# A change to a kernel

A Trainium2 kernel in raw Bass. Each change is traced through the code before it is run; then its result is given, and at the end why.

## The inputs

From the reference program:

~~~python
kernel_name = 'mk_flamingo_gated_d2_seqx_r4_698d0b'
~~~

The reference program's inputs, by name, type and shape:

~~~text
x: float32 [32, 112, 256]
ctx_768: float32 [32, 375, 192]
g_xattn: float32 [2]
g_ffn: float32 [2]
L0_xattn_Wq: float32 [256, 256]
L0_xattn_Wk: float32 [256, 192]
L0_xattn_Wv: float32 [256, 192]
L0_xattn_Wo: float32 [256, 256]
L0_xattn_bo: float32 [256]
L0_ffn_W: float32 [256, 256]
L0_ffn_b: float32 [256]
L0_ffn_lora_down: float32 [4, 100]
L0_ffn_lora_up: float32 [50, 4]
L0_ffn_down_aux: float32 [100, 256]
L0_ffn_up_aux: float32 [256, 50]
L1_xattn_Wq: float32 [256, 256]
L1_xattn_bq: float32 [256]
L1_xattn_Wk: float32 [192, 256]
L1_xattn_bk: float32 [256]
L1_xattn_Wv: float32 [192, 256]
L1_xattn_bv: float32 [256]
L1_ffn_W_qkv: float32 [256, 768]
L1_ffn_b_qkv: float32 [768]
L1_ffn_W_gate: float32 [256, 8]
L1_ffn_b_gate: float32 [8]
L1_ffn_W_experts: float32 [8, 256, 256]
L1_ffn_b_experts: float32 [8, 256]
~~~

## The kernel

This version passes the check below. Parts that the changes do not touch are left out, as marked.

~~~python
from contextlib import ExitStack
import concourse.bass as bass
from concourse import mybir
F32 = mybir.dt.float32
F16 = mybir.dt.float16
U32 = mybir.dt.uint32
ALU = mybir.AluOpType
ACT = mybir.ActivationFunctionType
AX = mybir.AxisListType
P = 128
SX = 16.0
SW = 256.0
SP = 1024.0
SZ = 4.0
EPS = 1e-5
DMA = 16
PEEL = 4
class Chain:
    def __init__(self, sem, steps, by=1):
        self.sem, self.steps, self.by = sem, steps.split(), by
    def after(self, step, b):
        return b * (self.by * len(self.steps)) + self.by * (self.steps.index(step) + 1)
def past(b):
    return not (isinstance(b, int) and b < 0)
def flamingo_kernel(nc, x, ctx_dup, consts, gates, bias_rows, w_lin, lora_downT, down_aux, lora_upT, up_auxT,
                    w_l1qT, w_l1kT, b_l1q, w_qk, w_vg, b_stack, w_exp, b_exp, out):
    NB, LQ, D = x.shape
    _, LKP, NKC, DUP = ctx_dup.shape
    LK = LKP * NKC
    KD = D // P
    H0, HD0 = 4, D // 4
    H1, HD1 = 16, D // 16
    E = w_exp.shape[2]
    NG = 4
    HG = H1 // NG
    with ExitStack() as ctx:
        def sb(name, shape, dt=F32):
            return ctx.enter_context(nc.sbuf_tensor(name, shape, dt))
        def pair(name, shape):
            return sb(name + "_hi", shape, F16), sb(name + "_lo", shape, F16)
        def chain(name, steps, by=1):
            return Chain(ctx.enter_context(nc.semaphore(name)), steps, by)
        def sem(name):
            return ctx.enter_context(nc.semaphore(name))
        bank = [ctx.enter_context(nc.psum_tensor(f"bank{n}", [P, 512], F32)) for n in range(8)]
# ... lines 46 to 54 left out
        gsc = sb("gsc", [LQ, 6])
# ... lines 56 to 70 left out
        wqk_hi, wqk_lo = pair("wqks", [P, KD, NQK])
        wvg_hi, wvg_lo = pair("wvgs", [P, KD, NVG])
# ... lines 73 to 76 left out
        b_A = stack[:, 0:D + 1]
        b_qk = stack[:, D + 1:D + 1 + NQK]
        b_vg = stack[:, D + 1 + NQK:NST]
# ... lines 80 to 87 stand in the diff
        def kvT0_lo(g): return kv[g][:, LK:2 * LK]
        def kvT1(g): return kv[g][:, 2 * LK:3 * LK]
        def kvn(g, part):
            o = 3 * LK + part * NKC * DUP
            return kv[g][0:LKP, o:o + NKC * DUP].rearrange("p (c d) -> p c d", c=NKC)
        k_hi, k_lo = pair("k", [P, KD, LK])
        v_hi, v_lo = pair("v", [LKP, NKC, H0, HD0 + 1])
        xin, xg = sb("xin", [LQ, D]), sb("xg", [LQ, D])
        x1, x1g = sb("x1", [LQ, D]), sb("x1g", [LQ, D])
        x2, x2g = sb("x2", [LQ, D]), sb("x2g", [LQ, D])
        x3, acc, xout = sb("x3", [LQ, D]), sb("acc", [LQ, D]), sb("xout", [LQ, D])
# ... lines 99 to 111 stand in the diff
        qc = sb("qc", [LQ, 1])
        mx1, mm1, nb1, rs1 = (sb(n, [LQ, 1]) for n in ("mx1", "mm1", "nb1", "rs1"))
        rr1, gr1 = sb("rr1", [LQ, 1]), sb("gr1", [LQ, 1])
        p1 = sb("p1", [LQ, LK])
        p1T_hi, p1T_lo = pair("p1T", [LKP, NKC, LQ])
        z_hi, z_lo = sb("z_hi", [P, KD, LQ], F16), sb("z_lo", [P, LQ], F16)
        q2_hi, q2_lo = pair("q2", [P, KD, LQ])
        k2_hi, k2_lo = pair("k2", [P, KD, 2, LQ])
        v2_hi, v2_lo = pair("v2", [LQ, H1, HD1 + 1])
        mg, ng, eg, sg = sb("mg", [LQ, 1]), sb("ng", [LQ, 1]), sb("eg", [LQ, E]), sb("sg", [LQ, 1])
        top, topi, topf = sb("top", [LQ, 8]), sb("topi", [LQ, 8], U32), sb("topf", [LQ, 2])
        pick0, pick1, comb = sb("pick0", [LQ, E]), sb("pick1", [LQ, E]), sb("comb", [LQ, E])
# ... lines 124 to 131 stand in the diff
            return 8 * c + [0, 1, 4, 5][r] + 2 * g
        loads = [sem(n) for n in ("consts_loaded", "linear_loaded", "lora_loaded", "layer1_loaded", "ffn1_loaded",
                                  "experts_loaded")]
        prep, prep_pe, prep_act, prep_pool = sem("prep_dve"), sem("prep_pe"), sem("prep_act"), sem("prep_pool")
        ctx_in = chain("ctx_in", "c", DMA)
        x_in = chain("x_in", "x", DMA)
        copyAB = chain("copyAB", "c", DMA)
        copyBC = chain("copyBC", "c", DMA)
        stored = chain("stored", "c", DMA)
        kvT = [chain(f"kvT{n}", "ps hi lo") for n in range(2)]
# ... lines 142 to 148 stand in the diff
        sc0 = [chain(f"sc0_{h}", "ps max negmax exp") for h in range(H0)]
        pt0 = [chain(f"pt0_{h}", "ps hi lo") for h in range(H0)]
        pv0 = chain("pv0", "ps recip norm")
        oTs = chain("oTs", "ps hi lo")
        wo_s = chain("wo_s", "ps x1")
        f0_s = chain("f0_s", "ps x2")
        qps = chain("qps", "ps hi lo c")
        sc1 = chain("sc1", "ps max max_c bias exp")
        rr1_s = chain("rr1_s", "recip gated")
        pt1 = chain("pt1", "ps hi lo")
        zs = chain("zs", "ps hi lo stack")
# ... lines 160 to 168 stand in the diff
        cb_s = chain("cb_s", "ps sum")
        fin = chain("fin", "sum")
        block = ctx.enter_context(nc.Block())
# ... lines 172 to 187 left out
                    sp.wait_ge(kvT[1].sem, kvT[1].after("ps", b - 1))
                if past(b - 1):
                    sp.wait_ge(kvn_split.sem, kvn_split.after("scaled", b - 1))
# ... lines 191 to 193 left out
                    sp.wait_ge(xg_s.sem, xg_s.after("sum", b - 1))
                if past(b - 1):
                    sp.wait_ge(ln[0].sem, ln[0].after("xn", b - 1))
# ... lines 197 to 214 left out
                        sp.wait_ge(zs.sem, zs.after("ps", b - 1))
# ... lines 216 to 218 left out
                    sp.wait_ge(kvT[1].sem, kvT[1].after("lo", a))
                    sp.wait_ge(kvn_split.sem, kvn_split.after("lo", a))
# ... lines 221 to 224 left out
                    sp.wait_ge(fin.sem, fin.after("sum", d))
# ... lines 226 to 237 left out
        def _(pe):
            mm = pe.matmul
            def group(o, terms):
                for n, (w, m) in enumerate(terms):
                    last = mm(o, w, m, start=(n == 0), stop=(n == len(terms) - 1))
                return last
            def three(wh, wl, mh, ml):
                return [(wh, mh), (wh, ml), (wl, mh)]
# ... lines 246 to 250 left out
            for c in range(KD):
                last = mm(bank[2][:, c * D:(c + 1) * D], t2[:, c * P:(c + 1) * P], uaT[:], start=True, stop=True)
            last.then_inc(prep_pe, 1)
            pe.wait_ge(loads[3], 3 * DMA)
            for m in range(KD):
# ... lines 256 to 262 stand in the diff
                if n == 0:
                    if past(a - 1):
                        pe.wait_ge(vproj[1].sem, vproj[1].after("lo", a - 1))
                else:
                    pe.wait_ge(kvT[0].sem, kvT[0].after("lo", a))
                for c in range(NKC):
                    last = pe.transpose(bank[0][:, c * LKP:(c + 1) * LKP], cin[:, c, n * P:(n + 1) * P],
                                        ident[0:LKP, 0:LKP])
                last.then_inc(kvT[n].sem, 1)
# ... lines 272 to 276 left out
            def project_k(m, a):
                if m == 0:
                    pe.wait_ge(kvT[1].sem, kvT[1].after("lo", a))
                else:
                    pe.wait_ge(kproj[0].sem, kproj[0].after("lo", a))
                group(bank[0][:, 0:LK], kv_terms(WK, slice(m * P, (m + 1) * P), slice(0, LK), True))\
                    .then_inc(kproj[m].sem, 1)
            def project_v(n, a):
                before = kproj[1] if n == 0 else vproj[0]
                pe.wait_ge(before.sem, before.after("lo", a))
                for k, c in enumerate([(0, 1), (2,)][n]):
                    last = group(bank[0][0:LKP, k * D:(k + 1) * D],
                                 kv_terms(WV, slice(0, D), slice(c * LKP, (c + 1) * LKP), False))
                last.then_inc(vproj[n].sem, 1)
            def norm_T(n, b, bk, free, step, fb):
                pe.wait_ge(ln[n].sem, ln[n].after("xn", b))
# ... lines 293 to 299 left out
                pe.wait_ge(xTs[0].sem, xTs[0].after("lo", b))
# ... lines 301 to 309 left out
            def scores0(h, b):
                pe.wait_ge(qs.sem, qs.after("lo", b))
                pe.wait_ge(kproj[1].sem, kproj[1].after("lo", b))
                if h == 0:
                    if past(b - 1):
                        pe.wait_ge(oTs.sem, oTs.after("lo", b - 1))
# ... lines 316 to 320 left out
            T_BANK = [2, 3, 4, 2]
            def probs0_T(h, b):
                pe.wait_ge(sc0[h].sem, sc0[h].after("exp", b))
                if h < 3:
                    pe.wait_ge(sc0[h + 1].sem, sc0[h + 1].after("exp", b))
                else:
                    pe.wait_ge(pt0[0].sem, pt0[0].after("lo", b))
                for c in range(NKC):
                    last = pe.transpose(bank[T_BANK[h]][0:LKP, c * LQ:(c + 1) * LQ], p0[:, h, c * LKP:(c + 1) * LKP],
                                        ident[0:LQ, 0:LQ])
                last.then_inc(pt0[h].sem, 1)
            def values0(b):
# ... lines 333 to 339 stand in the diff
                pe.wait_ge(pv0.sem, pv0.after("norm", b))
                pe.wait_ge(pt0[2].sem, pt0[2].after("lo", b))
                for c in range(KD):
                    last = pe.transpose(bank[4][:, c * LQ:(c + 1) * LQ], o0[:, c * P:(c + 1) * P], ident[0:LQ, 0:LQ])
                last.then_inc(oTs.sem, 1)
            def project_o(b):
                pe.wait_ge(oTs.sem, oTs.after("lo", b))
                group(bank[2][0:LQ, 0:D], [t for c in range(KD) for t in three(
                    oT_hi[:, c, :], oT_lo[:, c, :], lin_hi[:, WO, c, :], lin_lo[:, WO, c, :])]).then_inc(wo_s.sem, 1)
            def ffn0(c_):
                pe.wait_ge(xTs[1].sem, xTs[1].after("lo", c_))
# ... lines 351 to 353 left out
            def query_keys(c_):
                pe.wait_ge(xTs[2].sem, xTs[2].after("lo", c_))
# ... lines 356 to 363 left out
            def scores1(c_):
                pe.wait_ge(qps.sem, qps.after("c", c_))
                pe.wait_ge(copyBC.sem, copyBC.after("c", c_))
                group(bank[1][0:LQ, 0:LK],
                      [(qp_hi[:, 0, :], kvT0_hi(2)), (qp_hi[:, 0, :], kvT0_lo(2)), (qp_lo[:, 0, :], kvT0_hi(2)),
                       (qp_hi[:, 1, :], kvT1(2)), (qp_lo[:, 1, :], kvT1(2))]).then_inc(sc1.sem, 1)
            def probs1_T(c_):
                pe.wait_ge(sc1.sem, sc1.after("exp", c_))
                for c in range(NKC):
                    last = pe.transpose(bank[1][0:LKP, c * LQ:(c + 1) * LQ], p1[:, c * LKP:(c + 1) * LKP],
                                        ident[0:LQ, 0:LQ])
                last.then_inc(pt1.sem, 1)
            def sums1(c_):
                pe.wait_ge(pt1.sem, pt1.after("lo", c_))
                for m in range(KD):
                    cols = slice(m * P, (m + 1) * P)
                    last = group(bank[1][:, m * LQ:(m + 1) * LQ], [t for c in range(NKC) for t in three(
                        kvn(2, 0)[:, c, cols], kvn(2, 1)[:, c, cols], p1T_hi[:, c, :], p1T_lo[:, c, :])])
                last.then_inc(zs.sem, 1)
            def out1(c_):
                pe.wait_ge(zs.sem, zs.after("stack", c_))
                h, l = lin_hi[:, WV1], lin_lo[:, WV1]
                group(bank[1][0:LQ, 0:D], [(z_hi[:, 0, :], h[:, 0, :]), (z_hi[:, 0, :], l[:, 0, :]), (z_lo[:], h[:, 0, :]),
                                           (z_hi[:, 1, :], h[:, 1, :]), (z_hi[:, 1, :], l[:, 1, :])])\
                    .then_inc(o1_s.sem, 1)
            def project_qk(d):
                pe.wait_ge(xTs[3].sem, xTs[3].after("lo", d))
                if past(d - 1):
                    pe.wait_ge(cb_s.sem, cb_s.after("sum", d - 1))
# ... lines 393 to 400 left out
                    pe.wait_ge(moe[NG - 1].sem, moe[NG - 1].after("odd", d - 1))
# ... lines 402 to 418 left out
            def experts(j, d):
# ... lines 420 to 422 left out
                    pe.wait_ge(moe[j - 1].sem, moe[j - 1].after("odd", d))
# ... lines 424 to 428 left out
            def probs2_T(j, d):
                pe.wait_ge(sc2[1].sem, sc2[1].after("exp", d))
                if j >= 2:
                    pe.wait_ge(pt2[j - 2].sem, pt2[j - 2].after("lo", d))
                for s in range(HG):
                    last = pe.transpose(bank[5 + j % 2][0:LQ, s * LQ:(s + 1) * LQ], p2[:, HG * j + s, :],
                                        ident[0:LQ, 0:LQ])
                last.then_inc(pt2[j].sem, 1)
            def values2(d):
                pe.wait_ge(pt2[3].sem, pt2[3].after("lo", d))
# ... lines 439 to 445 stand in the diff
                pe.wait_ge(gate_s.sem, gate_s.after("bias", d))
                pe.transpose(bank[6][0:E, 0:LQ], cgb[:], ident[0:LQ, 0:LQ]).then_inc(cT_s.sem, 1)
            def expert_bias(d):
                pe.wait_ge(cT_s.sem, cT_s.after("copy", d))
# ... lines 450 to 499 stand in the diff
        def _(act):
            act.wait_ge(loads[0], 3 * DMA)
            act.activation(th[:], gate_in[:], ACT.Tanh).then_inc(prep_act, 1)
            def hi(ch, step, b, dst, src, scale, free, fstep, fb):
                act.wait_ge(ch.sem, ch.after(step, b))
                if past(fb):
                    act.wait_ge(free.sem, free.after(fstep, fb))
                act.activation(dst, src, ACT.Copy, scale=scale).then_inc(ch.sem, 1)
            def cols(n, k, w, rows=P):
                return bank[n][0:rows, 0:k * w].rearrange("p (k w) -> p k w", k=k)
# ... lines 510 to 513 left out
            def k_hi_part(m, a):
                hi(kproj[m], "ps", a, k_hi[:, m, :], bank[0][:, 0:LK], 1 / SW, sc0[3], "ps", a - 1)
            def v_hi_part(n, a):
                cs = [slice(0, 2), slice(2, 3)][n]
                k = cs.stop - cs.start
                act.wait_ge(vproj[n].sem, vproj[n].after("ps", a))
                if past(a - 1):
                    act.wait_ge(pv0.sem, pv0.after("ps", a - 1))
                act.activation(v_hi[:, cs, :, 0:HD0], cols(0, k, D, LKP).rearrange("p c (h e) -> p c h e", h=H0),
                               ACT.Copy, scale=1 / SW).then_inc(vproj[n].sem, 1)
            def exp0(h, b):
                act.wait_ge(sc0[h].sem, sc0[h].after("negmax", b))
                if past(b - 1):
                    act.wait_ge(pt0[h].sem, pt0[h].after("ps", b - 1))
# ... lines 528 to 534 stand in the diff
                    act.wait_ge(pt1.sem, pt1.after("ps", c - 1))
                if past(c - 1):
                    act.wait_ge(rr1_s.sem, rr1_s.after("recip", c - 1))
                act.activation(p1[:], bank[1][0:LQ, 0:LK], ACT.Exp, bias=nb1[:], scale=SX ** -2, accum_out=rs1[:])\
                    .then_inc(sc1.sem, 1)
            def qk_hi(d):
                hi(qk_s, "ps", d, q2_hi[:], cols(6, 2, LQ), 1 / SW, sc2[1], "ps", d - 1)
                for s in range(2):
                    last = act.activation(k2_hi[:, :, s, :], bank[6][:, 2 * LQ:4 * LQ].rearrange("p (k w) -> p k w", k=2),
                                          ACT.Identity, scale=parity[:, s:s + 1])
                last.then_inc(qk_s.sem, 1)
            def v2_hi_part(d):
                act.wait_ge(vg_s.sem, vg_s.after("ps", d))
                if past(d - 1):
                    act.wait_ge(pv2.sem, pv2.after("ps", d - 1))
                act.activation(v2_hi[:, :, 0:HD1], bank[7][0:LQ, 0:D].rearrange("p (h e) -> p h e", h=H1), ACT.Copy,
                               scale=1 / SW).then_inc(vg_s.sem, 1)
            def gate_exp(d):
                act.wait_ge(vg_s.sem, vg_s.after("negmax", d))
                if past(d - 1):
                    act.wait_ge(gate_s.sem, gate_s.after("recip", d - 1))
                act.activation(eg[:], bank[7][0:LQ, D:D + E], ACT.Exp, bias=ng[:], scale=1 / (SX * SW), accum_out=sg[:])\
                    .then_inc(vg_s.sem, 1)
            def exp2(c, d):
                act.wait_ge(sc2[c].sem, sc2[c].after("negmax", d))
                for j in (2 * c, 2 * c + 1):
                    if past(d - 1):
                        act.wait_ge(pt2[j].sem, pt2[j].after("ps", d - 1))
                for s in range(8):
# ... lines 564 to 606 stand in the diff
            ts, stt, tt = dve.tensor_scalar, dve.scalar_tensor_tensor, dve.tensor_tensor
            done = [0]
# ... lines 609 to 612 left out
            def split_w(dh, dl, src, scale=SW):
                prepared(ts(dh, src, scale, None, ALU.mult))
                prepared(stt(dl, src, scale, dh, ALU.mult, ALU.subtract))
# ... lines 616 to 636 left out
            prepared(dve.memset(v_hi[:, :, :, HD0:HD0 + 1], 1.0))
            prepared(dve.memset(v_lo[:, :, :, HD0:HD0 + 1], 0.0))
            prepared(dve.memset(v2_hi[:, :, HD1:HD1 + 1], 1.0))
            prepared(dve.memset(v2_lo[:, :, HD1:HD1 + 1], 0.0))
            prepared(dve.memset(ones16[:], SX))
            dve.wait_ge(prep_act, 1)
            for n, s in enumerate((1 / (SX * SW), 1 / (SX * SW), 1 / (SZ * SW), 1 / (SX * SW), 1.0, 1 / SX)):
                prepared(ts(gsc[:, n:n + 1], th[:, min(n, 3):min(n, 3) + 1], s, None, ALU.mult))
# ... lines 645 to 651 stand in the diff
                dve.wait_ge(ch.sem, ch.after("hi", b))
                if past(fb):
                    dve.wait_ge(free.sem, free.after(fstep, fb))
                stt(dst, src, scale, dst_hi, ALU.mult, ALU.subtract).then_inc(ch.sem, 1)
            def stats(n, src, ready, step, b):
                dve.wait_ge(ready.sem, ready.after(step, b))
                if past(b - 1):
                    dve.wait_ge(ln[n].sem, ln[n].after("mean_var", b - 1))
                dve.bn_stats(ln_st[n][:], src[:]).then_inc(ln[n].sem, 1)
            def mean_var(n, b):
                dve.wait_ge(ln[n].sem, ln[n].after("stats", b))
                dve.nop(nofuse=True)
                dve.bn_aggr(ln_mv[n][:], ln_st[n][:]).then_inc(ln[n].sem, 1)
            def ctxT_lo(n, a):
# ... lines 666 to 672 left out
            def v_lo_part(n, a):
                cs = [slice(0, 2), slice(2, 3)][n]
                k = cs.stop - cs.start
                dve.wait_ge(vproj[n].sem, vproj[n].after("hi", a))
                if past(a - 1):
                    dve.wait_ge(pv0.sem, pv0.after("ps", a - 1))
                for m, c in enumerate(range(cs.start, cs.stop)):
                    last = stt(v_lo[:, c, :, 0:HD0],
# ... lines 681 to 683 left out
            def max0(h, b):
                dve.wait_ge(sc0[h].sem, sc0[h].after("ps", b))
                if past(b - 1):
                    dve.wait_ge(sc0[h].sem, sc0[h].after("negmax", b - 1))
                dve.tensor_reduce(mx0[:, h:h + 1], bank[[4, 2, 3, 4][h]][0:LQ, 0:LK], AX.X, ALU.max)\
                    .then_inc(sc0[h].sem, 1)
            def negmax0(h, b):
                dve.wait_ge(sc0[h].sem, sc0[h].after("max", b))
                if past(b - 1):
# ... lines 693 to 699 stand in the diff
                dve.reciprocal(rec0[:].rearrange("p (h o) -> p h o", o=1), pv[:, :, HD0:HD0 + 1]).then_inc(pv0.sem, 1)
                dve.wait_ge(pv0.sem, pv0.after("recip", b))
                if past(b - 1):
                    dve.wait_ge(oTs.sem, oTs.after("ps", b - 1))
                tt(o0[:].rearrange("p (h e) -> p h e", h=H0), pv[:, :, 0:HD0],
                   rec0[:].rearrange("p (h o) -> p h o", o=1).broadcast_to([LQ, H0, HD0]), ALU.mult)\
                    .then_inc(pv0.sem, 1)
            def residual(ch, step, b, dst, bk, gate, base, base_s, frees):
                dve.wait_ge(ch.sem, ch.after("ps", b))
                dve.wait_ge(base_s.sem, base_s.after("sum", b))
# ... lines 710 to 713 left out
            def query_const(c):
                dve.wait_ge(qps.sem, qps.after("lo", c))
                if past(c - 1):
                    dve.wait_ge(sc1.sem, sc1.after("bias", c - 1))
                ts(qc[:], bank[1][0:LQ, KD * LQ:KD * LQ + 1], 1 / (SX * SW), None, ALU.mult).then_inc(qps.sem, 1)
            def max1(c):
                dve.wait_ge(sc1.sem, sc1.after("ps", c))
# ... lines 721 to 733 left out
                dve.wait_ge(rr1_s.sem, rr1_s.after("recip", c))
                if past(c - 1):
                    dve.wait_ge(o1_s.sem, o1_s.after("x3", c - 1))
# ... lines 737 to 739 left out
                dve.wait_ge(zs.sem, zs.after("hi", c))
                if past(c - 1):
                    dve.wait_ge(o1_s.sem, o1_s.after("ps", c - 1))
# ... lines 743 to 745 left out
            def out1_sum(c):
                dve.wait_ge(rr1_s.sem, rr1_s.after("gated", c))
                residual(o1_s, "x3", c, x3, 1, gr1[:, 0:1], x2g, x2g_s, [(ln[3], "xn"), (acc_s, "sum")])
# ... lines 749 to 751 left out
                    dve.wait_ge(sc2[1].sem, sc2[1].after("ps", d - 1))
# ... lines 753 to 760 left out
                    dve.wait_ge(pv2.sem, pv2.after("ps", d - 1))
# ... lines 762 to 770 left out
            def gate_top2(d):
                dve.wait_ge(vg_s.sem, vg_s.after("exp", d))
                if past(d - 1):
                    dve.wait_ge(gate_s.sem, gate_s.after("pick1", d - 1))
                dve.nop(nofuse=True)
                dve.max(top[:], eg[:]).then_inc(gate_s.sem, 1)
                dve.wait_ge(gate_s.sem, gate_s.after("top", d))
                dve.nop(nofuse=True)
                dve.max_index(topi[:], top[:], eg[:]).then_inc(gate_s.sem, 1)
                dve.wait_ge(gate_s.sem, gate_s.after("index", d))
                dve.tensor_copy(topf[:], topi[:, 0:2]).then_inc(gate_s.sem, 1)
                dve.wait_ge(gate_s.sem, gate_s.after("indexf", d))
                if past(d - 1):
                    dve.wait_ge(gate_s.sem, gate_s.after("comb", d - 1))
                ts(pick0[:], iota, topf[:, 0:1], top[:, 0:1], ALU.is_equal, ALU.mult).then_inc(gate_s.sem, 1)
# ... lines 786 to 801 stand in the diff
                    dve.wait_ge(sc2[c].sem, sc2[c].after("negmax", d - 1))
                for n in range(2):
                    o = 8 * c + 4 * n
                    dve.tensor_reduce(mx2[:, o:o + 4], cols(5 + n, 4, LQ, LQ), AX.X, ALU.max).then_inc(sc2[c].sem, 1)
                dve.wait_ge(sc2[c].sem, sc2[c].after("max_b", d))
                if past(d - 1):
# ... lines 808 to 829 stand in the diff
                dve.reciprocal(rec2[:].rearrange("p (h o) -> p h o", o=1), pv[:, :, HD1:HD1 + 1]).then_inc(pv2.sem, 1)
                dve.wait_ge(pv2.sem, pv2.after("recip", d))
                if past(d - 1):
                    dve.wait_ge(fin.sem, fin.after("sum", d - 1))
# ... lines 834 to 914 stand in the diff
                pool.nop(nofuse=True)
                pool.tensor_scalar(ln_ve[n][:], ln_mv[n][:, 1:2], EPS, None, ALU.add).then_inc(ln[n].sem, 1)
# ... lines 917 to 927 stand in the diff
                    pool.wait_ge(free.sem, free.after(fstep, b - 1))
                pool.tensor_tensor(dst[:], src[:], gbrow[:, n, :], ALU.add).then_inc(ch.sem, 1)
            def split_ctx(a):
                pool.wait_ge(ctx_in.sem, ctx_in.after("c", a))
# ... lines 932 to 961 stand in the diff
def kernel(x, ctx_768, g_xattn, g_ffn, L0_xattn_Wq, L0_xattn_Wk, L0_xattn_Wv, L0_xattn_Wo, L0_xattn_bo, L0_ffn_W,
           L0_ffn_b, L0_ffn_lora_down, L0_ffn_lora_up, L0_ffn_down_aux, L0_ffn_up_aux, L1_xattn_Wq, L1_xattn_bq,
# ... lines 964 to 969 left out
    B, LQ, D = x.shape
    LK, DK = ctx_768.shape[1:]
# ... lines 972 to 979 left out
    E = L1_ffn_W_gate.shape[1]
# ... lines 981 to 1017 left out
~~~

## The check

Each version is built for the chip and then run in the instruction-level simulator with its race detector on. The run must end, and the outputs must be finite and agree with the reference within bounds. A version can fail by a data race, a semaphore race, a deadlock, NaN or inf, wrong values, a read of memory that it has not written, or a refusal by the build. The simulator fills memory that was never written with NaN and refuses most reads of bytes that still belong to an earlier tile. The race detector takes semaphore waits and drains, with what follows from them, as order. Queue order serves between TensorE's matmuls and transposes, except in the row-tile case below; on another engine it does not order a compute instruction's write after an earlier compute instruction's read, whatever the distance. It also counts as data races, when nothing orders them, two engines on one PSUM bank and 32-partition quadrant, reads included; two matmuls from different row tiles of one tiling mode into one bank and quadrant; and two Pool instructions in which different Q7 cores both read or both write the same 16 partitions, the cores being counted from each operand's start partition. A wait on an engine's compute instruction covers its earlier compute instructions. Most reads of SBUF or PSUM bytes last written under another tensor's name are refused, padding included.

## Change 1, to the kernel above

~~~diff
--- before.py
+++ after.py
@@ -80,8 +80,8 @@
         wex = sb("wex", [P, KD, E, D])
         wex_hi, wex_lo = pair("wexs", [P, KD, E, D])
         bex = sb("bex", [E, D])
+        cinS = sb("cinS", [LKP, NKC, DUP])
         cin = sb("cin", [LKP, NKC, DUP])
-        cinS = sb("cinS", [LKP, NKC, DUP])
         NKV = 3 * LK + 2 * NKC * DUP
         kv = [sb(f"kv{g}", [P, NKV], F16) for g in "ABC"]
         def kvT0_hi(g): return kv[g][:, 0:LK]
@@ -99,13 +99,14 @@
         ln_st = [sb(f"ln{n}_st", [LQ, 6]) for n in range(4)]
         ln_mv = [sb(f"ln{n}_mv", [LQ, 2]) for n in range(4)]
         ln_ve = [sb(f"ln{n}_ve", [LQ, 1]) for n in range(4)]
+        ln_sh = [sb(f"ln{n}_sh", [LQ, 1]) for n in range(4)]
         ln_rs = [sb(f"ln{n}_rs", [LQ, 1]) for n in range(4)]
         xn = [sb(f"xn{n}", [LQ, D]) for n in range(4)]
         xT = [pair(f"xT{n}", [P, KD, LQ]) for n in range(4)]
         q_hi, q_lo = pair("q", [P, KD, LQ])
         mx0, nb0 = sb("mx0", [LQ, H0]), sb("nb0", [LQ, H0])
         p0 = sb("p0", [LQ, H0, LK])
-        p0T_hi, p0T_lo = pair("p0T", [LKP, H0, NKC, LQ])
+        p0T_hi, p0T_lo = pair("p0T", [LKP, H0, NKC, P])
         rec0, o0 = sb("rec0", [LQ, H0]), sb("o0", [LQ, D])
         oT_hi, oT_lo = pair("oT", [P, KD, LQ])
         qp_hi, qp_lo = pair("qp", [P, KD, LQ])
@@ -124,8 +125,9 @@
         rsg, cgS, cgb, cT = sb("rsg", [LQ, 1]), sb("cgS", [LQ, E]), sb("cgb", [LQ, E]), sb("cT", [E, LQ])
         mx2, nb2 = sb("mx2", [LQ, H1]), sb("nb2", [LQ, H1])
         p2 = sb("p2", [LQ, H1, LQ])
-        p2T_hi, p2T_lo = pair("p2T", [LQ, H1, LQ])
+        p2T_hi, p2T_lo = pair("p2T", [LQ, H1, P])
         rec2, o2 = sb("rec2", [LQ, H1]), sb("o2", [LQ, D])
+        part = sb("part", [LQ, E, D])
         def slot_head(s):
             c, r = divmod(s, 8)
             g, r = divmod(r, 4)
@@ -142,7 +144,7 @@
         kvn_split = chain("kvn_split", "scaled hi lo")
         kproj = [chain(f"kproj{n}", "ps hi lo") for n in range(2)]
         vproj = [chain(f"vproj{n}", "ps hi lo") for n in range(2)]
-        ln = [chain(f"ln{n}", "stats mean_var var_eps rstd xn") for n in range(4)]
+        ln = [chain(f"ln{n}", "stats mean_var var_eps rstd shift xn") for n in range(4)]
         xTs = [chain(f"xT{n}s", "ps hi lo") for n in range(4)]
         xg_s, x1g_s, x2g_s, acc_s = (chain(n, "sum") for n in ("xg_s", "x1g_s", "x2g_s", "acc_s"))
         qs = chain("qs", "ps hi lo")
@@ -160,9 +162,10 @@
         o1_s = chain("o1_s", "ps x3")
         qk_s = chain("qk_s", "ps qhi khi qlo klo")
         vg_s = chain("vg_s", "ps vhi vlo max negmax exp")
-        gate_s = chain("gate_s", "top index indexf pick0 pick1 comb recip scaled bias")
+        gate_s = chain("gate_s", "top index indexf pick0 pick1 comb recip bias scaled")
         sc2 = [chain(f"sc2_{c}", "half ps max_a max_b negmax exp") for c in range(2)]
         moe = [chain(f"moe{j}", "ps even odd") for j in range(NG)]
+        moe_sum = [chain(f"moe_sum{j}", "even odd") for j in range(NG)]
         pt2 = [chain(f"pt2_{j}", "ps hi lo") for j in range(NG)]
         pv2 = chain("pv2", "ps recip norm")
         cT_s = chain("cT_s", "ps copy")
@@ -256,7 +259,7 @@
                 group(bank[3 + m][:, 0:D + 1], [(l1q[:, c, m * P:(m + 1) * P], l1k[:, c, :]) for c in range(KD)])
             group(bank[5][0:2, 0:D + 1], [(l1b[:, c, :], l1k[:, c, :]) for c in range(KD)]).then_inc(prep_pe, 1)
             pe.wait_ge(prep, PREP)
-            pe.wait_ge(prep_pool, 3)
+            pe.wait_ge(prep_pool, 7)
             pe.wait_ge(loads[0], 3 * DMA)
             def ctxT(n, a):
                 pe.wait_ge(ctx_in.sem, ctx_in.after("c", a))
@@ -333,7 +336,7 @@
                 pe.wait_ge(pt0[3].sem, pt0[3].after("lo", b))
                 pe.wait_ge(vproj[1].sem, vproj[1].after("lo", b))
                 for h in range(H0):
-                    last = group(bank[3][0:LQ, h * (HD0 + 1):(h + 1) * (HD0 + 1)], [t for c in range(NKC) for t in three(
+                    last = group(bank[3][:, h * (HD0 + 1):(h + 1) * (HD0 + 1)], [t for c in range(NKC) for t in three(
                         p0T_hi[:, h, c, :], p0T_lo[:, h, c, :], v_hi[:, c, h, :], v_lo[:, c, h, :])])
                 last.then_inc(pv0.sem, 1)
             def out0_T(b):
@@ -439,7 +442,7 @@
                 W = HD1 + 1
                 for s in range(H1):
                     h = slot_head(s)
-                    last = group(bank[5][0:LQ, h * W:(h + 1) * W],
+                    last = group(bank[5][:, h * W:(h + 1) * W],
                                  three(p2T_hi[:, s, :], p2T_lo[:, s, :], v2_hi[:, h, :], v2_lo[:, h, :]))
                 last.then_inc(pv2.sem, 1)
             def combine_T(d):
@@ -450,50 +453,50 @@
                 mm(bank[6][0:LQ, 0:D], cT[:], bex[:], start=True, stop=True).then_inc(cb_s.sem, 1)
             def body(a, b, c, d):
                 A, B, C, DD = (v is not None for v in (a, b, c, d))
-                if B: norm_T(0, b, 2, wo_s, "x1", b - 1)
                 if C: norm_T(1, c, 1, o1_s, "x3", c - 1)
                 if DD: norm_T(3, d, 5, pv2, "norm", d - 1)
-                if B: project_q(b)
+                if B: norm_T(0, b, 2, wo_s, "x1", b - 1)
+                if B: project_k(0, b)
                 if C: ffn0(c)
                 if DD: project_qk(d)
+                if B: project_k(1, b)
+                if B: project_q(b)
                 if DD: project_vg(d)
+                if B: project_v(0, b)
+                if C: norm_T(2, c, 1, f0_s, "x2", c)
                 if B: scores0(0, b)
                 if B: scores0(1, b)
+                if B: project_v(1, b)
+                if C: query_keys(c)
+                if DD: scores2(0, 0, d)
+                if B: scores0(2, b)
+                if DD: scores2(0, 1, d)
                 if A: ctxT(0, a)
-                if DD: scores2(0, 0, d)
-                if C: norm_T(2, c, 1, f0_s, "x2", c)
-                if DD: scores2(0, 1, d)
-                if B: scores0(2, b)
+                if B: scores0(3, b)
+                if C: scores1(c)
+                if DD: experts(0, d)
+                if B: probs0_T(0, b)
+                if B: probs0_T(1, b)
                 if A: ctxT(1, a)
-                if DD: experts(0, d)
-                if B: scores0(3, b)
-                if C: query_keys(c)
-                if B: probs0_T(0, b)
                 if DD: scores2(1, 0, d)
-                if A: project_k(0, a)
+                if C: probs1_T(c)
                 if DD: scores2(1, 1, d)
-                if B: probs0_T(1, b)
-                if C: scores1(c)
+                if B: probs0_T(2, b)
+                if B: probs0_T(3, b)
                 if DD: experts(1, d)
-                if A: project_k(1, a)
-                if B: probs0_T(2, b)
+                if C: sums1(c)
+                if B: values0(b)
                 if DD: probs2_T(0, d)
-                if B: probs0_T(3, b)
                 if DD: probs2_T(1, d)
-                if C: probs1_T(c)
+                if C: out1(c)
+                if B: out0_T(b)
                 if DD: experts(2, d)
-                if B: values0(b)
-                if A: project_v(0, a)
+                if B: project_o(b)
                 if DD: probs2_T(2, d)
-                if C: sums1(c)
                 if DD: probs2_T(3, d)
-                if A: project_v(1, a)
-                if B: out0_T(b)
                 if DD: experts(3, d)
-                if C: out1(c)
-                if B: project_o(b)
+                if DD: combine_T(d)
                 if DD: values2(d)
-                if DD: combine_T(d)
                 if DD: expert_bias(d)
             iterations(pe, body)
         @block.scalar
@@ -528,7 +531,7 @@
                 act.activation(p0[:, h, :], bank[[4, 2, 3, 4][h]][0:LQ, 0:LK], ACT.Exp, bias=nb0[:, h:h + 1],
                                scale=HD0 ** -0.5 / SX ** 2).then_inc(sc0[h].sem, 1)
             def probs0_hi(h, b):
-                hi(pt0[h], "ps", b, p0T_hi[:, h], cols([2, 3, 4, 2][h], NKC, LQ, LKP), SP, pv0, "ps", b - 1)
+                hi(pt0[h], "ps", b, p0T_hi[:, h, :, 0:LQ], cols([2, 3, 4, 2][h], NKC, LQ, LKP), SP, pv0, "ps", b - 1)
             def exp1(c):
                 act.wait_ge(sc1.sem, sc1.after("bias", c))
                 if past(c - 1):
@@ -564,43 +567,56 @@
                     last = act.activation(p2[:, 8 * c + s, :], bank[5 + s // 4][0:LQ, s % 4 * LQ:(s % 4 + 1) * LQ],
                                           ACT.Exp, bias=nb2[:, 8 * c + s:8 * c + s + 1], scale=HD1 ** -0.5 / SX ** 2)
                 last.then_inc(sc2[c].sem, 1)
+            def weigh_experts(j, d):
+                act.wait_ge(moe[j].sem, moe[j].after("ps", d))
+                act.wait_ge(gate_s.sem, gate_s.after("scaled", d))
+                for n in range(2):
+                    e = 2 * j + n
+                    if past(d - 1):
+                        act.wait_ge(moe_sum[j].sem, moe_sum[j].after("odd", d - 1))
+                    act.activation(part[:, e, :], bank[7][0:LQ, n * D:(n + 1) * D], ACT.Identity, scale=cgS[:, e:e + 1])\
+                        .then_inc(moe[j].sem, 1)
             def probs2_hi(j, d):
-                hi(pt2[j], "ps", d, p2T_hi[:, HG * j:HG * j + HG], cols(5 + j % 2, HG, LQ, LQ), SP, pv2, "ps", d - 1)
+                hi(pt2[j], "ps", d, p2T_hi[:, HG * j:HG * j + HG, 0:LQ], cols(5 + j % 2, HG, LQ, LQ), SP, pv2, "ps", d - 1)
             def body(a, b, c, d):
                 A, B, C, DD = (v is not None for v in (a, b, c, d))
-                if B: hi(xTs[0], "ps", b, xT[0][0][:], cols(2, KD, LQ), SX, qs, "ps", b - 1)
                 if C: hi(xTs[1], "ps", c, xT[1][0][:], cols(1, KD, LQ), SX, f0_s, "ps", c - 1)
                 if DD: hi(xTs[3], "ps", d, xT[3][0][:], cols(5, KD, LQ), SX, moe[NG - 1], "ps", d - 1)
+                if B: hi(xTs[0], "ps", b, xT[0][0][:], cols(2, KD, LQ), SX, qs, "ps", b - 1)
+                if B: k_hi_part(0, b)
+                if DD: qk_hi(d)
+                if B: k_hi_part(1, b)
                 if B: hi(qs, "ps", b, q_hi[:], cols(3, KD, LQ), 1 / SW, sc0[3], "ps", b - 1)
-                if DD: qk_hi(d)
                 if DD: v2_hi_part(d)
+                if B: v_hi_part(0, b)
+                if C: hi(xTs[2], "ps", c, xT[2][0][:], cols(1, KD, LQ), SX, qps, "ps", c - 1)
+                if DD: gate_exp(d)
                 if B: exp0(0, b)
                 if B: exp0(1, b)
-                if DD: gate_exp(d)
+                if B: v_hi_part(1, b)
+                if C: hi(qps, "ps", c, qp_hi[:], cols(1, KD, LQ), 1 / SW, sc1, "ps", c - 1)
+                if B: exp0(2, b)
                 if A: ctxT_hi(0, a)
                 if DD: exp2(0, d)
-                if C: hi(xTs[2], "ps", c, xT[2][0][:], cols(1, KD, LQ), SX, qps, "ps", c - 1)
+                if B: exp0(3, b)
+                if DD: weigh_experts(0, d)
+                if C: exp1(c)
+                if B: probs0_hi(0, b)
+                if B: probs0_hi(1, b)
                 if A: ctxT_hi(1, a)
-                if B: exp0(2, b)
-                if B: exp0(3, b)
-                if C: hi(qps, "ps", c, qp_hi[:], cols(1, KD, LQ), 1 / SW, sc1, "ps", c - 1)
-                if B: probs0_hi(0, b)
-                if A: k_hi_part(0, a)
+                if C: hi(pt1, "ps", c, p1T_hi[:], cols(1, NKC, LQ, LKP), SP, zs, "ps", c - 1)
+                if B: probs0_hi(2, b)
+                if B: probs0_hi(3, b)
                 if DD: exp2(1, d)
-                if B: probs0_hi(1, b)
-                if C: exp1(c)
-                if A: k_hi_part(1, a)
-                if B: probs0_hi(2, b)
+                if C: hi(zs, "ps", c, z_hi[:], cols(1, KD, LQ), SZ / (SX * SP), o1_s, "ps", c - 1)
+                if DD: weigh_experts(1, d)
                 if DD: probs2_hi(0, d)
-                if B: probs0_hi(3, b)
                 if DD: probs2_hi(1, d)
-                if C: hi(pt1, "ps", c, p1T_hi[:], cols(1, NKC, LQ, LKP), SP, zs, "ps", c - 1)
-                if A: v_hi_part(0, a)
+                if B: hi(oTs, "ps", b, oT_hi[:], cols(4, KD, LQ), 1.0, wo_s, "ps", b - 1)
+                if DD: weigh_experts(2, d)
                 if DD: probs2_hi(2, d)
-                if C: hi(zs, "ps", c, z_hi[:], cols(1, KD, LQ), SZ / (SX * SP), o1_s, "ps", c - 1)
                 if DD: probs2_hi(3, d)
-                if A: v_hi_part(1, a)
-                if B: hi(oTs, "ps", b, oT_hi[:], cols(4, KD, LQ), 1.0, wo_s, "ps", b - 1)
+                if DD: weigh_experts(3, d)
             iterations(act, body)
         @block.vector
         def _(dve):
@@ -645,7 +661,7 @@
             for n in range(3):
                 prepared(ts(gbrow[:, n, :], brow[:, n, :], th[:, n:n + 1], None, ALU.mult))
             assert done[0] == PREP, done[0]
-            dve.wait_ge(prep_pool, 3)
+            dve.wait_ge(prep_pool, 7)
             def cols(n, k, w, rows=P):
                 return bank[n][0:rows, 0:k * w].rearrange("p (k w) -> p k w", k=k)
             def lo(ch, b, dst, src, scale, dst_hi, free, fstep, fb):
@@ -693,7 +709,8 @@
                     dve.wait_ge(sc0[h].sem, sc0[h].after("exp", b - 1))
                 ts(nb0[:, h:h + 1], mx0[:, h:h + 1], -(HD0 ** -0.5) / SX ** 2, None, ALU.mult).then_inc(sc0[h].sem, 1)
             def probs0_lo(h, b):
-                lo(pt0[h], b, p0T_lo[:, h], cols([2, 3, 4, 2][h], NKC, LQ, LKP), SP, p0T_hi[:, h], pv0, "ps", b - 1)
+                lo(pt0[h], b, p0T_lo[:, h, :, 0:LQ], cols([2, 3, 4, 2][h], NKC, LQ, LKP), SP, p0T_hi[:, h, :, 0:LQ], pv0,
+                   "ps", b - 1)
             def norm0(b):
                 pv = cols(3, H0, HD0 + 1, LQ)
                 dve.wait_ge(pv0.sem, pv0.after("ps", b))
@@ -786,16 +803,17 @@
                 ts(pick1[:], iota, topf[:, 1:2], top[:, 1:2], ALU.is_equal, ALU.mult).then_inc(gate_s.sem, 1)
                 dve.wait_ge(gate_s.sem, gate_s.after("pick1", d))
                 if past(d - 1):
-                    dve.wait_ge(gate_s.sem, gate_s.after("bias", d - 1))
+                    dve.wait_ge(gate_s.sem, gate_s.after("scaled", d - 1))
                 tt(comb[:], pick0[:], pick1[:], ALU.add).then_inc(gate_s.sem, 1)
                 dve.reciprocal(rsg[:], sg[:]).then_inc(gate_s.sem, 1)
                 dve.wait_ge(gate_s.sem, gate_s.after("recip", d))
                 if past(d - 1):
-                    dve.wait_ge(moe[NG - 1].sem, moe[NG - 1].after("odd", d - 1))
-                ts(cgS[:], comb[:], rsg[:], gsc[:, 3:4], ALU.mult, ALU.mult).then_inc(gate_s.sem, 1)
-                if past(d - 1):
                     dve.wait_ge(cT_s.sem, cT_s.after("ps", d - 1))
                 ts(cgb[:], comb[:], rsg[:], gsc[:, 4:5], ALU.mult, ALU.mult).then_inc(gate_s.sem, 1)
+                dve.wait_ge(gate_s.sem, gate_s.after("bias", d))
+                if past(d - 1):
+                    dve.wait_ge(moe[NG - 1].sem, moe[NG - 1].after("odd", d - 1))
+                ts(cgS[:], cgb[:], 1 / (SX * SW), None, ALU.mult).then_inc(gate_s.sem, 1)
             def max2(c, d):
                 dve.wait_ge(sc2[c].sem, sc2[c].after("ps", d))
                 if past(d - 1):
@@ -808,22 +826,9 @@
                     dve.wait_ge(sc2[c].sem, sc2[c].after("exp", d - 1))
                 ts(nb2[:, 8 * c:8 * c + 8], mx2[:, 8 * c:8 * c + 8], -(HD1 ** -0.5) / SX ** 2, None, ALU.mult)\
                     .then_inc(sc2[c].sem, 1)
-            def add_experts(j, d):
-                dve.wait_ge(moe[j].sem, moe[j].after("ps", d))
-                dve.wait_ge(gate_s.sem, gate_s.after("bias", d))
-                if j == 0:
-                    dve.wait_ge(acc_s.sem, acc_s.after("sum", d))
-                else:
-                    dve.wait_ge(moe[j - 1].sem, moe[j - 1].after("odd", d))
-                for n, step in enumerate(("even", "odd")):
-                    if n:
-                        dve.wait_ge(moe[j].sem, moe[j].after("even", d))
-                    e = 2 * j + n
-                    stt(acc[:], bank[7][0:LQ, n * D:(n + 1) * D], cgS[:, e:e + 1], acc[:], ALU.mult, ALU.add)\
-                        .then_inc(moe[j].sem, 1)
             def probs2_lo(j, d):
-                lo(pt2[j], d, p2T_lo[:, HG * j:HG * j + HG], cols(5 + j % 2, HG, LQ, LQ), SP, p2T_hi[:, HG * j:HG * j + HG],
-                   pv2, "ps", d - 1)
+                r = slice(HG * j, HG * j + HG)
+                lo(pt2[j], d, p2T_lo[:, r, 0:LQ], cols(5 + j % 2, HG, LQ, LQ), SP, p2T_hi[:, r, 0:LQ], pv2, "ps", d - 1)
             def norm2(d):
                 pv = cols(5, H1, HD1 + 1, LQ)
                 dve.wait_ge(pv2.sem, pv2.after("ps", d))
@@ -834,81 +839,76 @@
                 tt(o2[:].rearrange("p (h e) -> p h e", h=H1), pv[:, :, 0:HD1],
                    rec2[:].rearrange("p (h o) -> p h o", o=1).broadcast_to([LQ, H1, HD1]), ALU.mult)\
                     .then_inc(pv2.sem, 1)
-            def finish(d):
+            def combine_copy(d):
                 dve.wait_ge(cT_s.sem, cT_s.after("ps", d))
                 dve.tensor_copy(cT[:], bank[6][0:E, 0:LQ]).then_inc(cT_s.sem, 1)
+            def add_bias2(d):
                 dve.wait_ge(cb_s.sem, cb_s.after("ps", d))
-                dve.wait_ge(moe[NG - 1].sem, moe[NG - 1].after("odd", d))
-                tt(acc[:], bank[6][0:LQ, 0:D], acc[:], ALU.add).then_inc(cb_s.sem, 1)
-                dve.wait_ge(cb_s.sem, cb_s.after("sum", d))
                 dve.wait_ge(pv2.sem, pv2.after("norm", d))
-                if past(d - 1):
-                    dve.wait_ge(stored.sem, stored.after("c", d - 1))
-                stt(xout[:], o2[:], gsc[:, 5:6], acc[:], ALU.mult, ALU.add).then_inc(fin.sem, 1)
+                stt(o2[:], o2[:], gsc[:, 5:6], bank[6][0:LQ, 0:D], ALU.mult, ALU.add).then_inc(cb_s.sem, 1)
             def body(a, b, c, d):
                 A, B, C, DD = (v is not None for v in (a, b, c, d))
-                if C: stats(1, x1, wo_s, "x1", c)
-                if DD: stats(3, x3, o1_s, "x3", d)
-                if C: mean_var(1, c)
-                if DD: mean_var(3, d)
-                if B: lo(xTs[0], b, xT[0][1][:], cols(2, KD, LQ), SX, xT[0][0][:], qs, "ps", b - 1)
                 if C: lo(xTs[1], c, xT[1][1][:], cols(1, KD, LQ), SX, xT[1][0][:], f0_s, "ps", c - 1)
                 if DD: lo(xTs[3], d, xT[3][1][:], cols(5, KD, LQ), SX, xT[3][0][:], moe[NG - 1], "ps", d - 1)
-                if B: lo(qs, b, q_lo[:], cols(3, KD, LQ), 1 / SW, q_hi[:], sc0[3], "ps", b - 1)
+                if B: lo(xTs[0], b, xT[0][1][:], cols(2, KD, LQ), SX, xT[0][0][:], qs, "ps", b - 1)
+                if B: lo(kproj[0], b, k_lo[:, 0, :], bank[0][:, 0:LK], 1 / SW, k_hi[:, 0, :], sc0[3], "ps", b - 1)
                 if C: residual(f0_s, "x2", c, x2, 1, gsc[:, 1:2], x1g, x1g_s, [(ln[2], "xn"), (x2g_s, "sum")])
                 if C: stats(2, x2, f0_s, "x2", c)
+                if C: mean_var(2, c)
                 if DD: qk_lo(d)
-                if C: mean_var(2, c)
+                if B: lo(kproj[1], b, k_lo[:, 1, :], bank[0][:, 0:LK], 1 / SW, k_hi[:, 1, :], sc0[3], "ps", b - 1)
+                if B: lo(qs, b, q_lo[:], cols(3, KD, LQ), 1 / SW, q_hi[:], sc0[3], "ps", b - 1)
                 if DD: v2_lo_part(d)
+                if B: v_lo_part(0, b)
+                if C: lo(xTs[2], c, xT[2][1][:], cols(1, KD, LQ), SX, xT[2][0][:], qps, "ps", c - 1)
                 if B: max0(0, b)
+                if B: negmax0(0, b)
                 if B: max0(1, b)
-                if B: negmax0(0, b)
                 if B: negmax0(1, b)
-                if A: ctxT_lo(0, a)
-                if DD: max2(0, d)
+                if B: v_lo_part(1, b)
                 if DD: gate_top2(d)
-                if C: lo(xTs[2], c, xT[2][1][:], cols(1, KD, LQ), SX, xT[2][0][:], qps, "ps", c - 1)
+                if C: lo(qps, c, qp_lo[:], cols(1, KD, LQ), 1 / SW, qp_hi[:], sc1, "ps", c - 1)
+                if C: query_const(c)
                 if B: max0(2, b)
                 if B: negmax0(2, b)
-                if A: ctxT_lo(1, a)
-                if DD: add_experts(0, d)
+                if DD: max2(0, d)
+                if A: ctxT_lo(0, a)
                 if B: max0(3, b)
                 if B: negmax0(3, b)
-                if C: lo(qps, c, qp_lo[:], cols(1, KD, LQ), 1 / SW, qp_hi[:], sc1, "ps", c - 1)
-                if C: query_const(c)
+                if C: max1(c)
                 if B: probs0_lo(0, b)
+                if B: probs0_lo(1, b)
+                if A: ctxT_lo(1, a)
                 if DD: max2(1, d)
-                if A: lo(kproj[0], a, k_lo[:, 0, :], bank[0][:, 0:LK], 1 / SW, k_hi[:, 0, :], sc0[3], "ps", a - 1)
-                if B: probs0_lo(1, b)
-                if C: max1(c)
-                if DD: add_experts(1, d)
-                if A: lo(kproj[1], a, k_lo[:, 1, :], bank[0][:, 0:LK], 1 / SW, k_hi[:, 1, :], sc0[3], "ps", a - 1)
-                if A: stats(0, xin, x_in, "x", a)
-                if B: probs0_lo(2, b)
-                if A: mean_var(0, a)
-                if DD: probs2_lo(0, d)
-                if B: probs0_lo(3, b)
-                if DD: probs2_lo(1, d)
                 if C: recip1(c)
                 if C: lo(pt1, c, p1T_lo[:], cols(1, NKC, LQ, LKP), SP, p1T_hi[:], zs, "ps", c - 1)
-                if DD: add_experts(2, d)
+                if B: probs0_lo(2, b)
+                if B: probs0_lo(3, b)
+                if A: stats(0, xin, x_in, "x", a)
+                if C: z_parts(c)
+                if A: mean_var(0, a)
                 if B: norm0(b)
-                if A: v_lo_part(0, a)
+                if DD: probs2_lo(0, d)
+                if DD: probs2_lo(1, d)
+                if B: lo(oTs, b, oT_lo[:], cols(4, KD, LQ), 1.0, oT_hi[:], wo_s, "ps", b - 1)
+                if C: out1_sum(c)
+                if C: stats(3, x3, o1_s, "x3", c)
+                if C: mean_var(3, c)
+                if B: residual(wo_s, "x1", b, x1, 2, gsc[:, 0:1], xg, xg_s, [(ln[1], "xn"), (x1g_s, "sum")])
+                if B: stats(1, x1, wo_s, "x1", b)
                 if DD: probs2_lo(2, d)
-                if C: z_parts(c)
+                if B: mean_var(1, b)
                 if DD: probs2_lo(3, d)
-                if A: v_lo_part(1, a)
-                if B: lo(oTs, b, oT_lo[:], cols(4, KD, LQ), 1.0, oT_hi[:], wo_s, "ps", b - 1)
-                if DD: add_experts(3, d)
-                if C: out1_sum(c)
-                if B: residual(wo_s, "x1", b, x1, 2, gsc[:, 0:1], xg, xg_s, [(ln[1], "xn"), (x1g_s, "sum")])
+                if DD: combine_copy(d)
                 if DD: norm2(d)
-                if DD: finish(d)
+                if DD: add_bias2(d)
             iterations(dve, body)
         @block.gpsimd
         def _(pool):
             for g in range(3):
                 pool.memset(kv[g][:], 0.0).then_inc(prep_pool, 1)
+            for t in (p0T_hi, p0T_lo, p2T_hi, p2T_lo):
+                pool.memset(t[:], 0.0).then_inc(prep_pool, 1)
             pool.wait_ge(prep, PREP)
             def normalise(n, src, b):
                 pool.wait_ge(ln[n].sem, ln[n].after("mean_var", b))
@@ -917,11 +917,12 @@
                 pool.wait_ge(ln[n].sem, ln[n].after("var_eps", b))
                 pool.tensor_tensor(ln_rs[n][:], ln_ve[n][:], minus_half, ALU.pow).then_inc(ln[n].sem, 1)
                 pool.wait_ge(ln[n].sem, ln[n].after("rstd", b))
+                pool.tensor_tensor(ln_sh[n][:], ln_mv[n][:, 0:1], ln_rs[n][:], ALU.mult).then_inc(ln[n].sem, 1)
+                pool.wait_ge(ln[n].sem, ln[n].after("shift", b))
                 if past(b - 1):
                     pool.wait_ge(xTs[n].sem, xTs[n].after("ps", b - 1))
                 pool.nop(nofuse=True)
-                pool.tensor_scalar(xn[n][:], src[:], ln_mv[n][:, 0:1], ln_rs[n][:], ALU.subtract, ALU.mult)\
-                    .then_inc(ln[n].sem, 1)
+                pool.tensor_scalar(xn[n][:], src[:], ln_rs[n][:], ln_sh[n][:], ALU.mult, ALU.subtract).then_inc(ln[n].sem, 1)
             def add_bias(dst, src, n, ch, b, ready, step, free, fstep):
                 pool.wait_ge(ready.sem, ready.after(step, b))
                 if past(b - 1):
@@ -932,30 +933,48 @@
                 if past(a - 1):
                     pool.wait_ge(kvn_split.sem, kvn_split.after("lo", a - 1))
                 pool.nop(nofuse=True)
-                pool.tensor_scalar(cinS[:], cin[:], SX, None, ALU.mult).then_inc(kvn_split.sem, 1)
+                pool.tensor_scalar(cinS[:], cin[:], SX, 0.0, ALU.mult, ALU.add).then_inc(kvn_split.sem, 1)
                 pool.wait_ge(kvn_split.sem, kvn_split.after("scaled", a))
                 if past(a - 1):
                     pool.wait_ge(copyAB.sem, copyAB.after("c", a - 1))
                 pool.nop(nofuse=True)
-                pool.tensor_scalar(kvn(0, 0), cinS[:], 1.0, None, ALU.mult).then_inc(kvn_split.sem, 1)
+                pool.tensor_scalar(kvn(0, 0), cinS[:], 1.0, 0.0, ALU.mult, ALU.add).then_inc(kvn_split.sem, 1)
                 pool.wait_ge(kvn_split.sem, kvn_split.after("hi", a))
                 pool.tensor_tensor(kvn(0, 1), cinS[:], kvn(0, 0), ALU.subtract).then_inc(kvn_split.sem, 1)
+            def start_sum(d):
+                pool.wait_ge(o1_s.sem, o1_s.after("x3", d))
+                pool.nop(nofuse=True)
+                pool.tensor_scalar(acc[:], x3[:], 1.0, 0.0, ALU.mult, ALU.add).then_inc(acc_s.sem, 1)
+            def add_experts(j, d):
+                before = acc_s if j == 0 else moe_sum[j - 1]
+                pool.wait_ge(before.sem, before.after("sum" if j == 0 else "odd", d))
+                for n, step in enumerate(("even", "odd")):
+                    if n:
+                        pool.wait_ge(moe_sum[j].sem, moe_sum[j].after("even", d))
+                    pool.wait_ge(moe[j].sem, moe[j].after(step, d))
+                    pool.tensor_tensor(acc[:], part[:, 2 * j + n, :], acc[:], ALU.add).then_inc(moe_sum[j].sem, 1)
+            def finish(d):
+                pool.wait_ge(cb_s.sem, cb_s.after("sum", d))
+                pool.wait_ge(moe_sum[NG - 1].sem, moe_sum[NG - 1].after("odd", d))
+                if past(d - 1):
+                    pool.wait_ge(stored.sem, stored.after("c", d - 1))
+                pool.tensor_tensor(xout[:], o2[:], acc[:], ALU.add).then_inc(fin.sem, 1)
             def body(a, b, c, d):
                 A, B, C, DD = (v is not None for v in (a, b, c, d))
                 if C: normalise(1, x1, c)
                 if DD: normalise(3, x3, d)
-                if DD:
-                    if past(d - 1):
-                        pool.wait_ge(fin.sem, fin.after("sum", d - 1))
-                    pool.wait_ge(o1_s.sem, o1_s.after("x3", d))
-                    pool.nop(nofuse=True)
-                    pool.tensor_scalar(acc[:], x3[:], 1.0, None, ALU.mult).then_inc(acc_s.sem, 1)
+                if DD: start_sum(d)
                 if C: add_bias(x1g, x1, 1, x1g_s, c, wo_s, "x1", f0_s, "x2")
                 if B: add_bias(xg, xin, 0, xg_s, b, x_in, "x", wo_s, "x1")
                 if C: normalise(2, x2, c)
+                if C: add_bias(x2g, x2, 2, x2g_s, c, f0_s, "x2", o1_s, "x3")
+                if DD: add_experts(0, d)
+                if A: normalise(0, xin, a)
                 if A: split_ctx(a)
-                if C: add_bias(x2g, x2, 2, x2g_s, c, f0_s, "x2", o1_s, "x3")
-                if A: normalise(0, xin, a)
+                if DD: add_experts(1, d)
+                if DD: add_experts(2, d)
+                if DD: add_experts(3, d)
+                if DD: finish(d)
             iterations(pool, body)
 PREP = 33
 _OUT = ((32, 112, 256), "float32")
~~~

### Trace

1. Hunks in order.
   - `cin`/`cinS` swap order. `ln_sh` is added. `p0T` and `p2T` widen from LQ to P columns. `part` [LQ,E,D] is added.
   - The `ln` chain gains `shift`. `gate_s` ends in `bias scaled`. `moe_sum` is added.
   - PE and DVE wait `prep_pool` 7. `values0`/`values2` write all 128 partitions of banks 3 and 5.
   - The PE order is rewritten: K/V projections move to stage B, and `combine_T` moves ahead of `values2`.
   - ACT gets `weigh_experts` (bank 7 to `part`) and a new order. DVE gets a new order, `combine_copy`, `add_bias2`, and the `cgb`/`cgS` swap.
   - Pool gets four memsets, the shift form of normalise, `start_sum`, `add_experts` and `finish`.

2. Sizes. `_OUT` gives LQ=112, D=256. NG=4 with two experts per group gives E=8. `part` costs 8·256·4 = 8192 B per partition. The padding costs 4·3·16·2·2 = 768 B and 16·16·2·2 = 1024 B. The total cannot be formed from the printed lines.

3. Are the padded columns defined before `values0` reads them? Pool memsets `p0T_hi, p0T_lo, p2T_hi, p2T_lo`, so the increments are 3+4 = 7, and PE waits 7. ACT writes `p0T_hi[:, h, :, 0:LQ]` after `pt0[h]` "ps", a PE increment behind that wait. Output partitions 112–127 lie in quadrant 3, already used by 112 rows, so no new quadrant is touched.

4. Layer norm. Per item `ln[n]` gets stats, mean_var (DVE), then var_eps, rstd, shift, xn (Pool): six increments for six names. `mean*rs` is subtracted from `x*rs`, the same value as before. Could stats(b) overtake xn(b-1)? For n=1, `residual(wo_s, "x1", ..., [(ln[1], "xn"), ...])` precedes `stats(1, x1, ...)` on DVE; n=2 and n=3 have the same guard. For n=0 the load waits `ln[0].after("xn", b - 1)`. The counter stays sound, and the wait for rstd(b) also covers the old reader of `ln_sh`.

5. K/V in stage B. In a body with a=5, b=4, `project_k(0, 4)` waits kvT[1] lo 4, done in the previous body. `ctxT(0, 5)` waits `vproj[1].after("lo", a - 1)` = item 4, and `project_v(1, b)` comes earlier on PE. Bank 0 and the transposed context are thus overwritten only after item 4 is projected. `k_hi` is freed by sc0[3] "ps" of b-1. This holds. The body of `kv_terms` is left out.

6. Gate. `cgb` is written at step 8 (`bias`), and `cgS` is `cgb/(SX*SW)` at step 9, matching gsc[:,3] = th3/(SX·SW) against gsc[:,4] = th3. `comb` now waits `scaled` of d-1, which orders the old `cgb` read before the new `cgb` write. `combine_T` waits `bias`, and ACT waits `scaled`. Values and order agree.

7. Removed `fin` wait before `acc` is rewritten. Does anything order finish(d-1)'s read of `acc` before start_sum(d)'s write? Both are on Pool. `normalise(3, x3, d)` runs between them, and its `pool.wait_ge(ln[n].sem, ln[n].after("var_eps", b))` awaits a Pool instruction issued after finish(d-1). A wait on an engine's compute instruction covers its earlier compute instructions, so this pair is ordered.

8. Experts. ACT reads bank 7 and increments moe even and odd. PE reuses bank 7 after `moe[j - 1].after("odd", d)`. `part` is freed by moe_sum[j] odd of d-1. Pool adds wait each moe step and the previous moe_sum. All Pool operands are SBUF. `add_bias2` takes a single PSUM input, bank 6, on DVE. All legal.

9. Cross-engine order, one full body. DVE `max2(0)` needs scores2(0,1), issued before ctxT(0,a). ACT `exp1` follows weigh_experts(0), fed by experts(0), issued after scores1. ACT `hi(oTs)` sits before weigh_experts(2), and PE issues out0_T before experts(2). `probs2_lo(2)` follows `residual(wo_s)`, and project_o is issued before probs2_T(2). `combine_copy` follows `probs2_lo(3)`, needing combine_T. No cycle appears in the printed lines.

10. Bank 6 at the tail of stage D. The old PE order was `values2(d)`, then `combine_T(d)`. `values2` opens with `pe.wait_ge(pt2[3].sem, pt2[3].after("lo", d))`, so bank 6, where probs2_T(3) lands (5 + 3%2 = 6), had been read by then. The new order is probs2_T(3), experts(3), combine_T, values2.

11. What holds `combine_T` now? Its whole body is `pe.wait_ge(gate_s.sem, gate_s.after("bias", d))` and `pe.transpose(bank[6][0:E, 0:LQ], ...)`. For d=0 the wait is value 8, met by `gate_top2(0)`, which DVE runs before `max2(0)`, long before any probs2 transpose. It says nothing about pt2[3].

12. Could an earlier PE wait cover the readers?
   - probs2_T(3) waits pt2[1] lo: 3 for d=0. That precedes its own transpose and so cannot cover its readers.
   - experts(3) waits moe[2] odd (3 for d=0), incremented by weigh_experts(2). ACT order is weigh_experts(2), probs2_hi(2), probs2_hi(3), weigh_experts(3), so moe[2] odd fires before the ACT read of bank 6.
   - The DVE reader `probs2_lo(3, d)` comes after `mean_var(1, b)` and waits pt2[3] hi. No wait printed between probs2_T(3) and combine_T names DVE work that late.
   - Parts of `experts` are left out; its printed wait is the moe one, and nothing visible there mentions pt2.

13. The accesses meet. combine_T writes partitions 0–7, columns 0–111 of bank 6. `cols(5 + j % 2, HG, LQ, LQ)` with j=3 reads partitions 0–111, columns 0–447 of bank 6. They share bytes, bank and quadrant 0. The Trainium skill's PSUM page states that a TensorE write against a ScalarE or VectorE read in one bank and quadrant is a collision with no hardware arbitration. The write could also replace the first head's probabilities in that group before they are split.

14. Other bank-6 and bank-5 uses. expert_bias waits `cT_s` copy, incremented by DVE after probs2_lo(3), so it is ordered. values2 on bank 5 still waits pt2[3] lo, and DVE runs probs2_lo(2) first. Only the moved combine_T is exposed.

15. Weighing. The missing pt2[3] wait in front of combine_T is present for every d, starting with the first D item, and does not depend on timing for a detector that, between engines, counts only waits and drains. Wrong values would be a consequence of the same fault, behind the race report. No deadlock or build fault was found. The forecast is a data race on PSUM bank 6 between combine_T's transpose and probs2_hi(3)/probs2_lo(3).

Verdict before the run: it fails with a data race (chance of passing: 4 in 100).

### Result

The version failed with a data race.

~~~text
PsumBankConflict: PSUM bank conflict (core 0): Activation READ(bank6) and the earlier PE WRITE(bank6) both use PSUM bank 6, partitions 0-31, and nothing orders them: the earlier instruction is PE instruction #581 and engine Activation is only synchronized with PE instructions through #574.
Prior Instruction I-930 :  PE Matmult wait:S[gate_s]>=8 out=[dt.float32@bank6_set:[[512, 8], [1, 112]]] in=[dt.float32@cst_set:[[140, 112], [1, 112]], dt.float32@cgb_set:[[8, 112], [1, 8]]] start_tensor_calc=True stop_tensor_calc=True is_transpose=True tile_size=(128, 32) tile_position=(0, 0)  update:S[cT_s]++1
Current Instruction I-2498 : ACT Activation wait:S[pt2_3]>=1 out=[dt.float16@p2T_hi_set+1536:[[2048, 112], [128, 4], [1, 112]]] in=[dt.float32@bank6_set:[[512, 112], [1, 448]], 0, 1024, 0] func=ActivationFunctionType.Copy  update:S[pt2_3]++1
~~~

## Trying a fix

Steps 10 to 13 found this. PE I-930 (#581), waiting only `gate_s>=8`, is `combine_T`. Activation I-2498, waiting `pt2_3>=1`, is `probs2_hi(3, 0)`, synchronized with PE through #574. The moved transpose needs its own wait for `pt2[3]` "lo", which covers both bank 6 readers.

~~~diff
--- before.py
+++ after.py
@@ -448,4 +448,5 @@
             def combine_T(d):
                 pe.wait_ge(gate_s.sem, gate_s.after("bias", d))
+                pe.wait_ge(pt2[3].sem, pt2[3].after("lo", d))
                 pe.transpose(bank[6][0:E, 0:LQ], cgb[:], ident[0:LQ, 0:LQ]).then_inc(cT_s.sem, 1)
             def expert_bias(d):
~~~

The "lo" increment follows the DVE read, which itself waits for the ACT "hi" increment, so the transpose comes after both readers. No deadlock is expected: ACT runs `probs2_hi(3)` and DVE runs `probs2_lo(3)` before anything that needs `combine_T`, and the same wait already opened `values2`. Semaphore counts and space stay the same. The main risk is a second race hidden by the early stop, most likely in the reordered stages or left-out bodies. Chance of passing: 77 in 100.

The patched version passed the check.

The pass confirms that waiting for `pt2[3]` "lo" closes the bank 6 race and that the check finds no second fault behind it; the patched version was not run on a chip. This is a cure: `combine_T` keeps its place ahead of `values2`. What it gives up is the transpose's freedom to overlap the split of the last block. The wait kept in `values2` for the same value is now redundant, and harmless.

## Why change 1 failed

The deciding rule comes from the check: accesses of two engines to one PSUM bank and quadrant must be ordered by waits or drains, or by what follows from them. Before the change, `values2(d)` stood ahead of `combine_T(d)`, and its opening wait protected the transpose too. A chip could be harmed as well, depending on timing: even without a collision, a write that comes early destroys bytes still to be read.

The trace in hindsight. The forecast was right. Steps 10 to 13 decided it, and they hold. Step 12 rested partly on the left-out lines of `experts`; the message, in which the PE write ran before the ACT read, settles that nothing there covers the ACT reader, and the pass of the patched version agrees with the cause. That pass also settles, for the simulator, the doubts closed in steps 3 to 9 and 14, and the space sum left open in step 2. Steps 5 and 9 leaned on unseen parts too. The trace named no second fault, and none showed.

To carry over. When instructions are reordered on the PE queue, list the waits each moved instruction had inherited from the one formerly ahead of it, and check that its own waits, or those still ahead of it, cover every other engine's earlier access to the PSUM bank and quadrants it writes.
